# A change to a kernel

A Trainium2 kernel in raw Bass. Each change is traced through the code before it is run; then its result is given, and at the end why.

## The inputs

From the reference program:

~~~python
kernel_name = 'mk_gps_d2_gnn_r32_a1d1ba'
~~~

The reference program's inputs, by name, type and shape:

~~~text
x: float32 [3125, 256]
src: int32 [50000]
dst: int32 [50000]
edge_attr_3: float32 [50000, 3]
L0_gnn_W: float32 [256, 256]
L0_gnn_a_src: float32 [8, 32]
L0_gnn_a_dst: float32 [8, 32]
L0_gnn_edge_W: float32 [256, 3]
L0_gnn_edge_b: float32 [256]
L0_gnn_bias: float32 [256]
L0_mix_wq: float32 [256, 256]
L0_mix_wk: float32 [256, 256]
L0_mix_wv: float32 [256, 256]
L0_mix_wo: float32 [256, 256]
L0_mix_bo: float32 [256]
L0_mix_ln_k_g: float32 [64]
L0_mix_ln_k_b: float32 [64]
L0_mix_ln_v_g: float32 [64]
L0_mix_ln_v_b: float32 [64]
L0_ffn_gate_w: float32 [256, 8]
L0_ffn_gate_b: float32 [8]
L0_ffn_w1: float32 [8, 256, 1024]
L0_ffn_b1: float32 [8, 1024]
L0_ffn_w2: float32 [8, 1024, 256]
L0_ffn_b2: float32 [8, 256]
L1_gnn_W1: float32 [256, 512]
L1_gnn_att_src1: float32 [4, 128]
L1_gnn_att_dst1: float32 [4, 128]
L1_gnn_b1: float32 [512]
L1_gnn_W2: float32 [512, 256]
L1_gnn_att_src2: float32 [1, 256]
L1_gnn_att_dst2: float32 [1, 256]
L1_gnn_b2: float32 [256]
L1_mix_W_qkv: float32 [256, 384]
L1_mix_W_out: float32 [128, 256]
L1_mix_b_out: float32 [256]
L1_ffn_router_w: float32 [32, 256]
L1_ffn_router_b: float32 [32]
L1_ffn_W1: float32 [32, 256, 64]
L1_ffn_b1: float32 [32, 64]
L1_ffn_W2: float32 [32, 64, 256]
L1_ffn_b2: float32 [32, 256]
~~~

## The kernel

This version passes the check below. Parts that the changes do not touch are left out, as marked.

~~~python
from contextlib import ExitStack
import concourse.bass as bass
from concourse import mybir
F32 = mybir.dt.float32
BF16 = mybir.dt.bfloat16
I32 = mybir.dt.int32
FP8 = mybir.dt.float8e4
ALU = mybir.AluOpType
ACT = mybir.ActivationFunctionType
AX = mybir.AxisListType.X
P = 128
N = 3125
D = 256
E = 50000
NT = -(-N // P)
NLAST = N - (NT - 1) * P
NPAD = NT * P
U = 5
EB = 256
NB = -(-E // EB)
W = NB + NT - 1
SUB = EB // P
WS = W * SUB
WC = 2
WP = W // WC
# ... lines 26 to 28 left out
H0, DH0 = 8, 32
# ... lines 30 to 36 left out
ENC_ROWS = 3 * (3 * 3 + 1)
WSP = 448
C0, C1, C2 = 16, 32, 112
ROW0 = H0 * (DH0 + 1)
# ... lines 41 to 50 left out
TERMS_AT = NT * 3 * (D + H0) // 2
PEN_AT = {H0: 9900, H1: 10300, 1: 3100}
# ... lines 53 to 99 left out
def aligned(engine, first, last):
    return engine.bass.Fori(first, last, engines=[engine.engine], head_slot={engine.engine: 0})
# ... lines 102 to 112 left out
def norm_tiles(st):
    T = {"stats": st.sbuf("ln_stats", [P, NT, 6])}
    for n in ("total", "gap", "within", "mean", "gap2", "within2", "var", "std", "rstd", "shift"):
        T[n] = st.sbuf("ln_" + n, [P, NT])
    return T
def chunk_moments(dve, step, K, T, c, s_var):
    part = slice(c * U, (c + 1) * U)
    stats = T["stats"]
# ... lines 121 to 123 left out
    dve.tensor_tensor(T["total"][:, part], stats[:, part, 1], stats[:, part, 4], ALU.add)
    dve.tensor_tensor(T["gap"][:, part], stats[:, part, 1], stats[:, part, 4], ALU.subtract)
    step(dve.tensor_tensor(T["within"][:, part], stats[:, part, 2], stats[:, part, 5], ALU.add))
    dve.tensor_scalar(T["mean"][:, part], T["total"][:, part], 0.5, None, ALU.mult)
    dve.tensor_tensor(T["gap2"][:, part], T["gap"][:, part], T["gap"][:, part], ALU.mult)
    step(dve.tensor_scalar(T["within2"][:, part], T["within"][:, part], 1.0 / D, None, ALU.mult))
    dve.scalar_tensor_tensor(T["var"][:, part], T["gap2"][:, part], 0.25, T["within2"][:, part], ALU.mult, ALU.add).then_inc(s_var, 1)
def chunk_invert(dve, step, T, c, s_std, s_rstd):
    part = slice(c * U, (c + 1) * U)
    dve.wait_ge(s_std, c + 1)
    step(dve.reciprocal(T["rstd"][:, part], T["std"][:, part]))
    dve.scalar_tensor_tensor(T["shift"][:, part], T["mean"][:, part], -1.0, T["rstd"][:, part], ALU.mult, ALU.mult).then_inc(s_rstd, 1)
def chunk_norm(act, K, T, c, s_var, s_std, s_rstd, s_xn):
    part = slice(c * U, (c + 1) * U)
    act.wait_ge(s_var, c + 1)
    act.activation(T["std"][:, part], T["var"][:, part], ACT.Sqrt, bias=K.eps[:, 0:1]).then_inc(s_std, 1)
    act.wait_ge(s_rstd, c + 1)
    for t in range(c * U, (c + 1) * U):
        act.activation(K.xn[:, t, :], K.x[:, t, :], ACT.Identity, scale=T["rstd"][:, t:t + 1], bias=T["shift"][:, t:t + 1]).then_inc(s_xn, 1)
def items_project_l0(prog, K, A):
    with Stage(prog, "items") as st:
        def carve(i):
            rows = K.xn[0:WP, :, :].rearrange("p t d -> p (t d)")[:, i * WC * EB:(i + 1) * WC * EB]
# ... lines 147 to 149 left out
        w = K.al[:, 0:2 * (D + 2 * H0)].rearrange("p (k n) -> p k n", k=2)
# ... lines 151 to 153 left out
        T = norm_tiles(st)
# ... lines 155 to 162 left out
        w_col = st.sbuf("w_col", [WP, WC])
        w_id = st.sbuf("w_id", [WP, WC])
        passed = K.arena_a[:, 0:W * (NT - 1)].rearrange("p (w t) -> p w t", w=W)
        passed_c = st.sbuf("passed_c", [WP, WC, NT - 1])
        t_f = st.sbuf("t_f", [P, W])
        key_i = st.sbuf("key_i", [P, NT - 1], I32)
        t_c = st.sbuf("t_c", [WP, WC])
        t_first = st.sbuf("t_first", [WP, WC])
        b_col = st.sbuf("b_col", [WP, WC, 3], I32)
        b_f = st.sbuf("b_f", [WP, WC])
        gsrc = st.sbuf("gsrc", [WP, WC, EB], I32)
        gdst = st.sbuf("gdst", [WP, WC, EB], I32)
        past = W * (NT - 1) + E0 * CAP * D // P // 4
        gattr = K.arena_a[0:WP, past:past + WC * 3 * EB].rearrange("p (c a e) -> p c a e", c=WC, a=3)
        attr_rest = K.arena_a[0:WP, past + 1536:past + 3072].rearrange("p (c a e) -> p c a e", c=WC, a=3)
        attr_parts = K.arena_a[0:WP, past + 3072:past + 3072 + WC * 10 * EB // 2].bitcast(BF16).rearrange("p (c k e) -> p c k e", c=WC, k=10)
# ... lines 179 to 184 left out
        clip = st.sbuf("clip", [WP, WC, EB], BF16)
        place = st.sbuf("place", [WP, WC, EB], BF16)
# ... lines 187 to 190 left out
        last = carve(9)
# ... lines 192 to 199 left out
        ps_total = ps_edge[:, 0, 4 * WP:4 * WP + NT - 1]
        ps_blk = ps_edge[:, 2, 0:4 * NBP].rearrange("p (c s n) -> p c s n", c=2, s=SUB)
        ps_turn = ps_edge[:, :, 0:4 * WP].rearrange("p r (c n) -> p r c n", n=WP)
        ps_x = st.psum("ps_x", [P, 2, 512])
        ps_h = st.psum("ps_h", [P, HR, 512])
        s_w, s_mul, s_wa, s_var, s_std, s_rstd = (st.sem(n) for n in ("w", "mul", "wa", "var", "std", "rstd"))
        s_xn, s_across, s_xt, s_h, s_hout, s_adout, s_one, s_table = (
# ... lines 207 to 219 left out
        s_shift = st.sem("shift")
        s_pen = st.sem("pen")
        s_turn = st.sem("turn")
        s_turned = st.sem("turned")
        s_srcf = st.sem("srcf")
        s_zero = st.sem("zero")
        s_parts = st.sem("parts")
# ... lines 227 to 232 stand in the diff
            sp.dma_start(edges[:, :], dst.rearrange("b e -> (b e)").rearrange("(p j) -> p j", p=P)).then_inc(s_edges, 16)
            sp.dma_start(blk_i, K.src_s.rearrange("(c p) e -> p c e", c=2)).then_inc(s_blk, 16)
            sp.dma_start(w[:, :, 0:D], A["g0_wt"].rearrange("(k p) n -> p k n", p=P)).then_inc(s_w, 16)
            load_rows(sp, s_w, att[:, 0, :], A["g0_as"])
            load_rows(sp, s_w, att[:, 1, :], A["g0_ad"])
            sp.dma_start(K.x[:, 0:NT - 1, :], x[0:(NT - 1) * P, :].rearrange("(t p) d -> p t d", p=P)).then_inc(s_x, 16)
            sp.wait_ge(s_xpad, 2)
            sp.dma_start(K.x[0:NLAST, NT - 1, :], x[(NT - 1) * P:N, :]).then_inc(s_x, 16)
            sp.wait_ge(s_zero, 1)
            zrows = K.slots.rearrange("s d -> (s d)").rearrange("(q p j) -> q p j", q=4, p=P)
            for q in range(4):
# ... lines 244 to 249 stand in the diff
            sp.wait_ge(s_shift, 48)
            sp.dma_start(key_prev[:, :, :], key_flat[0:WS * P].rearrange("(c p e) -> p c e", c=WC, p=WP)).then_inc(s_rows, 16)
            sp.dma_start(key_next[:, :, :], key_flat[2:2 + WS * P].rearrange("(c p e) -> p c e", c=WC, p=WP)).then_inc(s_rows, 16)
# ... lines 253 to 258 stand in the diff
            sp.dma_start(K.pen[0:WS * P].rearrange("(c p e) -> p c e", c=WC, p=WP), pen[:, :, :]).then_inc(s_store, 16)
# ... lines 260 to 275 stand in the diff
            sp.wait_ge(s_table, 16 * 2 * (NT // U))
        @block.scalar
        def _(act):
            def out(t):
                act.wait_ge(s_h, t + 1)
# ... lines 281 to 293 stand in the diff
            for t in range(NT):
                if t + 2 < NT:
                    norm(t + 2)
                act.wait_ge(s_across, t + 1)
                act.activation(K.xn_t[:, :, t * P:(t + 1) * P], ps_x[:, t % 2, 0:D].rearrange("p (k n) -> p k n", k=2), ACT.Copy).then_inc(s_xt, 1)
# ... lines 299 to 304 stand in the diff
            pool.memset(zeros[:, :], 0.0).then_inc(s_zero, 1)
            pool.memset(K.tab0[:, :, :].rearrange("p t (h r) -> p (t h) r", r=R)[:, :, DH0:R], 1.0).then_inc(s_one, 1)
            pool.iota(w_row[:, :], [[EB, W]], base=EB, channel_multiplier=0, allow_small_or_imprecise_dtypes=True).then_inc(s_const, 1)
            pool.iota(w_col[:, :], [[EB * WP, WC]], base=EB, channel_multiplier=EB, allow_small_or_imprecise_dtypes=True).then_inc(s_const, 1)
            pool.iota(w_id[:, :], [[WP, WC]], base=0, channel_multiplier=1, allow_small_or_imprecise_dtypes=True).then_inc(s_const, 1)
            pool.iota(t_step[:, :], [[EB, NT - 1]], base=EB, channel_multiplier=0, allow_small_or_imprecise_dtypes=True).then_inc(s_const, 1)
            pool.iota(K.iota_row[:, :], [[1, P]], base=0, channel_multiplier=0, allow_small_or_imprecise_dtypes=True).then_inc(s_const, 1)
            pool.iota(K.iota_part[:, :], [[0, 1]], base=0, channel_multiplier=1, allow_small_or_imprecise_dtypes=True).then_inc(s_const, 1)
# ... lines 313 to 325 left out
        def _(dve):
# ... lines 327 to 333 left out
            dve.memset(K.eps[:, :], LN_EPS)
# ... lines 335 to 344 left out
            step(dve.tensor_tensor(passed_c[:, :, :], w_col[:, :].unsqueeze(2).broadcast_to([WP, WC, NT - 1]),
                              key_t[0:WP, :].unsqueeze(1).broadcast_to([WP, WC, NT - 1]), ALU.is_gt))
# ... lines 347 to 354 left out
            dve.wait_ge(s_w, 16 * 3)
            for a in range(2):
                dve.tensor_tensor(att_w[:, a, :, :], w[:, :, 0:D], att[:, a, :].unsqueeze(1).broadcast_to([P, 2, D]), ALU.mult).then_inc(s_mul, 1)
            for a in range(2):
                dve.wait_ge(s_mul, a + 1)
                dve.tensor_reduce(w[:, :, D + a * H0:D + (a + 1) * H0], att_w[:, a, :, :].rearrange("p k (h d) -> p k h d", h=H0),
                                  AX, ALU.add).then_inc(s_wa, 1)
# ... lines 362 to 369 stand in the diff
                                   key_t[:, :].unsqueeze(1).broadcast_to([P, W, NT - 1]), ALU.is_gt))
            dve.wait_ge(s_gather, 16 * 5 * WC)
            dve.tensor_copy(src_f[:, :, :], gsrc[:, :, :]).then_inc(s_srcf, 1)
            step(dve.tensor_copy(dst_f[:, :, :], gdst[:, :, :]))
            for c in range(WC):
                ins = dve.tensor_scalar(rel[:, c, :], dst_f[:, c, :], t_first[:, c:c + 1], None, ALU.subtract)
            ins.then_inc(s_srcf, 1)
# ... lines 377 to 392 left out
            dve.wait_ge(s_blkout, 1)
            dve.wait_ge(s_rows, 32)
            dve.tensor_tensor(last[:, :, :], key[:, :, :], key_next[:, :, :], ALU.not_equal).then_inc(s_srcf, 1)
# ... lines 396 to 399 left out
            part_step = Steps(dve, s_parts)
            part_step(dve.memset(attr_parts[:, :, 9, :], 1.0))
            split3(part_step, [attr_parts[:, :, 3 * k:3 * k + 3, :] for k in range(3)], gattr, [attr_rest, attr_rest])
# ... lines 403 to 412 left out
        def _(pe):
# ... lines 414 to 417 left out
            def turn(r, rows):
                pe.wait_ge(s_srcf, r + 1)
                for c in range(WC):
                    for s in range(SUB):
                        ins = pe.transpose(ps_turn[:, r, c * SUB + s, :], rows[:, c, s * P:(s + 1) * P], K.ident[0:WP, 0:WP])
                ins.then_inc(s_turn, 1)
            def project(t):
                pe.wait_ge(s_xt, t + 1)
                if t >= HR:
                    pe.wait_ge(s_hout, t - HR + 1)
                for k in range(2):
                    ins = pe.matmul(ps_h[:, t % HR, 0:D + 2 * H0], lhsT=K.xn_t[:, k, t * P:(t + 1) * P], rhs=w[:, k, :],
# ... lines 430 to 435 left out
            ins.then_inc(s_blkps, 1)
            pe.wait_ge(s_wa, 2)
            for t in range(NT):
                pe.wait_ge(s_xn, t + 1)
                if t >= 2:
                    pe.wait_ge(s_xt, t - 1)
                pe.transpose(ps_x[:, t % 2, 0:P], xn[:, t % XR, 0:P], K.ident[:, :])
                pe.transpose(ps_x[:, t % 2, P:D], xn[:, t % XR, P:D], K.ident[:, :]).then_inc(s_across, 1)
                if t >= 1:
                    project(t - 1)
                if t == 6:
                    turn(0, src_f)
                    turn(1, rel)
                if t == 15:
                    pe.wait_ge(s_blkout, 1)
                    turn(2, last)
            project(NT - 1)
def order_edges(prog, K, A):
    SLOTS = NB * EB
    L = SLOTS // P
    dst = A["dst"].rearrange("b e -> (b e)")
    with Stage(prog, "order") as st:
        here = K.xn[:, 0:2, :].rearrange("p t d -> p (t d)")[:, 0:L].bitcast(I32)
        after = K.xn[:, 2:4, :].rearrange("p t d -> p (t d)")[:, 0:L].bitcast(I32)
        falls = K.xn[:, 4:6, :].rearrange("p t d -> p (t d)")[:, 0:L]
        fall = st.sbuf("fall", [P, 1])
        flag = st.sbuf("flag", [P, 1], I32)
# ... lines 463 to 604 left out
def early_terms(K):
    n = 2 * SUB * H0
    fits = (SRC_AT - WS * H0) // n
# ... lines 608 to 610 left out
    return (K.al[:, WS * H0:WS * H0 + fits * n], K.arena_a[:, far:far + more * n],
            K.xn[:, :, :].rearrange("p t d -> p (t d)")[:, free:])
def near_parts(K):
    near = K.arena_a[:, 0:NT * 3 * (D + H0) // 2].bitcast(BF16).rearrange("p (t c d) -> p t c d", t=NT, c=3)
    return near, [near[:, :, c, :].rearrange("p t (h r) -> p t h r", h=H0) for c in range(3)]
def linear_attention_l0(prog, K, A):
    with Stage(prog, "mix0") as st:
        GS, QR = 2 * SUB, 3
# ... lines 619 to 621 left out
        rows = flat[:, U * 2 * D:U * 2 * D + QR * GS * (ROW0 + H0)].rearrange("p (q k r) -> p q k r", q=QR, k=GS)
        terms = [home.rearrange("p (g k h) -> p g k h", k=GS, h=H0) for home in early_terms(K)]
# ... lines 624 to 637 left out
        R = ENC_ROWS
        near_h = near_parts(K)[1]
        by_head = [part[:, :, :, 0:DH0] for part in near_h]
        feats = K.tab0[:, :, :].rearrange("p t (h r) -> p t h r", h=H0)[:, :, :, 0:DH0]
        home = NT * 3 * (D + H0) // 2
        temps = [flat[:, n * U * D:(n + 1) * U * D] for n in range(2)] + [K.arena_a[:, home + n * U * D:home + (n + 1) * U * D] for n in range(2)]
        temps = [temp.rearrange("p (t h d) -> p t h d", t=U, h=H0) for temp in temps]
# ... lines 645 to 648 left out
        rest = st.sbuf("rest", [P, NT, H0])
# ... lines 650 to 655 left out
        s_w, s_kv, s_kvout, s_dve, s_cen, s_sq, s_var, s_std, s_norm = (
            st.sem(n) for n in ("w", "kv", "kvout", "dve", "cen", "sq", "var", "std", "norm"))
        s_wkv = st.sem("wkv")
        bias = st.sbuf("bias", [P, 2, D])
        s_bias = st.sem("bias")
# ... lines 661 to 663 left out
        def _(sp):
# ... lines 665 to 673 left out
            load_rows(sp, s_bias, bias[:, 0, :], A["g0_b"])
            load_rows(sp, s_bias, bias[:, 1, :], A["m0_bo"])
            for g in range(EARLY0):
                q = g % QR
                sp.wait_ge(s_gath[q], gathered[q] + 16 * GS * (g // QR + 1))
                sp.dma_start(K.edge_h0[g * GS * P:(g + 1) * GS * P, :].rearrange("(k p) r -> p k r", p=P),
                             rows[:, q, :, 0:ROW0]).then_inc(s_kept[q], 16)
                sp.dma_start(home_of[g], rows[:, q, :, ROW0:ROW0 + H0]).then_inc(s_kept[q], 16)
# ... lines 682 to 684 left out
        def _(pool):
            st.clear_stale(pool)
            for g in range(EARLY0):
# ... lines 688 to 690 left out
                for k in range(GS):
                    pool.indirect_dma_start(rows[:, q, k, :], None, K.table0[:, :],
# ... lines 693 to 723 left out
        def _(act):
# ... lines 725 to 729 left out
            for c in range(NT // U):
# ... lines 731 to 734 left out
                act.wait_ge(s_var, c + 1)
                act.activation(gstd[:, :], gsq[:, :], ACT.Sqrt, scale=1.0 / MD, bias=K.eps[:, 0:1]).then_inc(s_std, 1)
# ... lines 737 to 743 left out
            for u in range(NT // U):
                t = slice(u * U, (u + 1) * U)
# ... lines 746 to 753 left out
        def _(dve):
# ... lines 755 to 757 left out
            step(dve.tensor_tensor(bias[:, 0, :], bias[:, 0, :], bias[:, 1, :], ALU.add))
            for c in range(NT // U):
# ... lines 760 to 770 left out
                ins = dve.tensor_tensor(x_c, x_c, bias[:, 0, :].unsqueeze(1).broadcast_to([P, U, D]), ALU.add)
# ... lines 772 to 774 left out
                dve.tensor_reduce(gsq[:, :], square[:, :, :].rearrange("p t (g d) -> p (t g) d", d=MD), AX, ALU.add).then_inc(s_var, 1)
                dve.wait_ge(s_std, c + 1)
# ... lines 777 to 797 left out
            def upper(u):
                t = slice(u * U, (u + 1) * U)
                dve.wait_ge(s_round, u + 1)
                dve.tensor_tensor(temps[u % 4], feats[:, t], by_head[0][:, t], ALU.subtract).then_inc(s_rest, 1)
            def lower(u):
                t = slice(u * U, (u + 1) * U)
# ... lines 804 to 813 left out
            split3(step, [near_h[c][:, :, :, DH0] for c in range(3)], K.att_n[:, :, H0:2 * H0], [rest[:, :, :]] * 2)
# ... lines 815 to 827 left out
def edge_scores_l0(prog, K, A):
    H, C = H0, C0
    with Stage(prog, "score0") as st:
        G, Q, U2, QR = 2, 5, 2, 6
        GS = G * SUB
        R = ENC_ROWS
# ... lines 834 to 837 left out
        enc = flat[:, WS * H:WS * H + U2 * SUB * ROW0].rearrange("p (u n) -> p u n", u=U2)
        U3 = 3
        prod = flat[:, WS * H + U2 * SUB * ROW0:WS * H + (U2 + U3) * SUB * ROW0].rearrange("p (u n) -> p u n", u=U3)
# ... lines 841 to 843 left out
        rows = K.arena_b[:, 0:QR * GS * (ROW0 + H)].rearrange("p (q k r) -> p q k r", q=QR, k=GS)
# ... lines 845 to 848 left out
        s_hot, s_fin, s_copied, s_one, s_en, s_hd, s_enc, s_prod, s_red = (
# ... lines 850 to 869 left out
        def _(sp):
            def load(g):
# ... lines 872 to 878 left out
                sp.dma_start(attr[:, q, :], bass.AP(tensor=K.attr_parts.tensor, offset=g * (G * EB), ap=[[0, 3], [W * EB, R // 3], [1, G * EB]])).then_inc(s_load[q], 16)
            def keep(n):
                g, q = EARLY0 + n, n % QR
                sp.wait_ge(s_gath[q], gathered[q] + 16 * GS * (n // QR + 1))
                sp.dma_start(K.edge_h0[g * GS * P:(g + 1) * GS * P, :].rearrange("(k p) r -> p k r", p=P),
                             rows[:, q, :, 0:ROW0]).then_inc(s_kept[q], 16)
# ... lines 885 to 899 left out
        def _(pool):
            st.clear_stale(pool)
            for n in range(late):
# ... lines 903 to 906 left out
                for k in range(GS):
                    pool.indirect_dma_start(rows[:, q, k, :], None, K.table0[:, :],
                                            bass.IndirectOffsetOnAxis(ap=K.src_blk[:, g * GS + k:g * GS + k + 1], axis=0)).then_inc(s_gath[q], 16)
        @block.tensor
        def _(pe):
            pe.sem_inc(s_hd, G * Q)
            pe.wait_ge(s_one, 1)
            with aligned(pe, 0, turns) as i:
                for q in range(Q):
                    g = i * Q + q
                    pe.wait_ge(s_hot, g + 1)
                    for m in range(G):
                        w = g * G + m
                        window = pe.value_load(K.window[0:1, bass.ds(w, 1)], min_val=0, max_val=NT - 1)
                        edges = [slice(m * EB + s * P, m * EB + (s + 1) * P) for s in range(SUB)]
# ... lines 922 to 931 left out
        def _(act):
# ... lines 933 to 938 left out
            def sources(n):
# ... lines 940 to 943 left out
                act.activation(terms[:, g * GS * H:(g + 1) * GS * H].rearrange("p (s h) -> p s h", h=H), rows[:, q, :, ROW0:ROW0 + H], ACT.Copy).then_inc(s_copied, 1)
# ... lines 945 to 966 left out
        def _(dve):
# ... lines 968 to 972 left out
            def product(w):
# ... lines 974 to 977 left out
                dve.tensor_tensor(prod[:, w % U3, :].rearrange("p (s d) -> p s d", s=SUB), enc[:, m, :].rearrange("p (s d) -> p s d", s=SUB),
                                  ps_hd[:, m, :, 0:ROW0], ALU.mult).then_inc(s_prod, 1)
# ... lines 980 to 985 left out
            dve.memset(enc.rearrange("p u (k r) -> p (u k) r", r=DH0 + 1)[:, :, DH0:DH0 + 1], 1.0).then_inc(s_one, 1)
# ... lines 987 to 1021 left out
def store_rows(queue, K, kept, first, rows, count, s_free):
    Q = rows.shape[1]
    for n in range(count):
        q = n % Q
        queue.wait_ge(K.gath[q], K.gathered[q] + 16 * SUB * (n // Q + 1))
        queue.dma_start(kept[(first + n) * EB:(first + n + 1) * EB, :].rearrange("(s p) r -> p s r", p=P),
                        rows[:, q, :, :]).then_inc(s_free[q], 16)
    for q in range(Q):
        queue.wait_ge(s_free[q], 16 * len(range(q, count, Q)))
# ... lines 1031 to 1033 left out
def edge_scores_l1(prog, K, name, H, C, RW, table, kept, A):
    with Stage(prog, name) as st:
# ... lines 1036 to 1070 left out
        if H == 1:
            bias = K.al[:, 2048:2048 + 2 * D].rearrange("p (a d) -> p a d", a=2)
            mix_at = (ps_t[:, 0:D], ps_n[:, 1, 0:D])
            s_bias, s_biased, s_mix, s_mixed = (st.sem(n) for n in ("bias", "biased", "mix", "mixed"))
        block = st.block()
        @block.sync
        def _(sp):
            if H == 1:
                load_rows(sp, s_bias, bias[:, 0, :], A["g1_b2"])
                load_rows(sp, s_bias, bias[:, 1, :], A["m1_bo"])
# ... lines 1081 to 1098 left out
        def _(pe):
            pe.sem_inc(s_mm, QL)
            for h in range(H):
                ins = pe.transpose(ps_t[0:NT, h * P:(h + 1) * P], K.att_n[:, :, H + h], K.ident[:, :])
# ... lines 1103 to 1136 left out
        def _(dve):
# ... lines 1138 to 1153 left out
            def turn(i, head=False):
                for q in range(QL):
                    mask(i, q)
                    if q:
                        total(i, q - 1)
                    elif not head:
                        total(i - 1, QL - 1)
# ... lines 1161 to 1164 left out
            split3(step, [src_terms[:, c, :, :] for c in range(3)], K.att_n[:, :, 0:H].rearrange("p t h -> p h t"), [rest[:, r, :, :] for r in range(2)])
# ... lines 1166 to 1189 left out
            if H == 1:
                dve.wait_ge(s_bias, 32)
                dve.tensor_tensor(bias[:, 0, :], bias[:, 0, :], bias[:, 1, :], ALU.add).then_inc(s_biased, 1)
                dve.wait_ge(s_biased, 1)
                for c in range(NT // U):
                    t = slice(c * U, (c + 1) * U)
                    ins = dve.tensor_tensor(K.x[:, t, :], K.x[:, t, :], bias[:, 0, :].unsqueeze(1).broadcast_to([P, U, D]), ALU.add)
# ... lines 1197 to 1204 left out
def segment_softmax(prog, K, name, H, C, keep_max=None, RW=0, table=None, kept=None, A=None):
# ... lines 1206 to 1208 left out
    with Stage(prog, name) as st:
        al = K.al[:, 0:WSP * H].rearrange("p (s h) -> p s h", h=H)
        turn = K.xn[:, :, :].rearrange("p t d -> p (t d)")[:, 0:WSP * H]
# ... lines 1212 to 1224 left out
        s_turn, s_score, s_step, s_end, s_endrow = (st.sem(n) for n in ("turn", "score", "step", "end", "endrow"))
# ... lines 1226 to 1231 left out
        mixed = NT if H == H0 else 0
# ... lines 1233 to 1237 left out
        blanks = K.slots1.shape[0] // (4 * P) if H == H0 else 0
# ... lines 1239 to 1258 left out
        def _(pe):
            def mix(first, last):
                for t in range(first, last):
# ... lines 1262 to 1326 left out
        def _(dve):
# ... lines 1328 to 1337 left out
            for d, (out, reset, data, last) in enumerate(((run[:, :], pen_p, score[:, :], L - 1),
# ... lines 1339 to 1341 left out
                dve.tensor_copy(ends[:, d, 0:1], whole[:, last:last + 1]).then_inc(s_end, 1)
# ... lines 1343 to 1345 left out
                order = slice(None) if d == 0 else slice(None, None, -1)
# ... lines 1347 to 1354 left out
            if mixed:
                for c in range(NT // U):
                    t = slice(c * U, (c + 1) * U)
# ... lines 1358 to 1364 left out
def aggregate(prog, K, name, H, RW, table, kept, acc, extra):
    X = extra.shape[2]
    B = 1 if RW <= 512 else 2
    part = -(-(RW + X) // B)
    with Stage(prog, name) as st:
# ... lines 1370 to 1383 left out
        s_ready, s_act, s_sum, s_acc, s_pad, s_one, s_away, s_clear = (
# ... lines 1385 to 1420 left out
        def _(act):
            def one_hot(w):
                for s in range(SUB):
                    ins = act.activation(away[:, w % 2, s, :], K.iota_row[:, :], ACT.Abs, bias=K.rel_col[:, w * SUB + s:w * SUB + s + 1], scale=-1.0)
# ... lines 1425 to 1428 left out
                act.activation(hot[:, w % QH, :, :], away[:, w % 2, :, :], ACT.Relu, bias=one[:, 0:1], scale=-1.0).then_inc(s_act, 1)
            none = K.eps[:, 0:1].unsqueeze(2).broadcast_to([P, half, acc.shape[2]])
            act.activation(acc[:, 0:half, :], none, ACT.Copy, scale=0.0).then_inc(s_clear, 1)
            if by_act:
                act.wait_ge(s_one, 1)
# ... lines 1434 to 1461 left out
        def _(dve):
# ... lines 1463 to 1479 left out
            if by_act:
                dve.memset(one[:, :], 1.0).then_inc(s_one, 1)
            same = K.eps[:, 0:1].unsqueeze(2).broadcast_to([P, NT - half, acc.shape[2]])
# ... lines 1483 to 1498 left out
def aggregate_l0(prog, K):
    H, acc = H0, K.acc0
    R = DH0 + 1
    with Stage(prog, "sum0") as st:
        Q, J = 10, 20
        al = K.al[:, 0:WS * H].rearrange("p (s h) -> p s h", h=H)
        rows = K.xn[:, :, :].rearrange("p t d -> p (t d)")[:, 0:Q * SUB * ROW0].rearrange("p (q s r) -> p q s r", q=Q, s=SUB)
        hot = st.sbuf("hot", [P, Q, SUB, P])
        none = st.sbuf("none", [P, ROW0])
# ... lines 1508 to 1523 left out
        def _(act):
            act.wait_ge(s_none, 1)
            for t in range(NT):
                end = act.value_load(K.tile_end[0:1, t:t + 1], min_val=1, max_val=W)
                act.wait_ge(s_sum, end + Q)
                act.activation(acc[:, t, :], ps[:, t % BANKS, 0:ROW0], ACT.Copy).then_inc(s_out, 1)
                act.wait_ge(s_out, t + 1)
                if t + BANKS < NT:
                    act.activation(ps[:, t % BANKS, 0:ROW0], none[:, :], ACT.Copy).then_inc(s_free, 1)
# ... lines 1533 to 1536 left out
        def _(pe):
            pe.sem_inc(s_sum, Q)
            pe.wait_ge(s_none, 1)
            for u in range(BANKS):
                ins = pe.matmul(ps[:, u, 0:ROW0], lhsT=K.ident[:, :], rhs=none[:, :], start=True, stop=True)
            ins.then_inc(s_free, BANKS)
            with aligned(pe, 0, turns) as i:
                for j in range(J):
# ... lines 1545 to 1551 left out
                    for s in range(SUB):
                        ins = pe.matmul(ps[:, bass.ds(banks[j % 4], 1), 0:ROW0].rearrange("p a c -> p (a c)"), lhsT=hot[:, q, s, :], rhs=rows[:, q, s, :],
# ... lines 1554 to 1571 left out
def first_best(dve, step, logits, bias, code, EX, tmp, best, hot, pick):
    shape = [P, NT, EX]
    step(dve.tensor_tensor(logits, logits, bias.unsqueeze(1).broadcast_to(shape), ALU.add))
# ... lines 1575 to 1587 left out
def finish_route_l0(prog, K, A):
    FAR = 1.0e6
    with Stage(prog, "route0") as st:
        acc = K.acc0[:, :, :].rearrange("p t (h r) -> p t h r", r=DH0 + 1)
        den, rden = st.sbuf("den", [P, NT, H0]), st.sbuf("rden", [P, NT, H0])
        T = norm_tiles(st)
# ... lines 1594 to 1600 left out
        logits, tmp, hot, before, placed = (st.sbuf(n, [P, NT, E0]) for n in ("logits", "tmp", "hot", "before", "placed"))
# ... lines 1602 to 1606 left out
        s_joined, s_var, s_std, s_rstd, s_xn, s_turn, s_xt = (st.sem(n) for n in ("joined", "var", "std", "rstd", "xn", "turn", "xt"))
# ... lines 1608 to 1659 left out
        def _(act):
            for c in range(chunks):
                chunk_norm(act, K, T, c, s_var, s_std, s_rstd, s_xn)
# ... lines 1663 to 1668 left out
        def _(dve):
# ... lines 1670 to 1676 left out
            for c in range(chunks):
                t = slice(c * U, (c + 1) * U)
                part, xc = acc[:, t, :, 0:DH0], K.x[:, t, :].rearrange("p t (h d) -> p t h d", h=H0)
                step(dve.tensor_tensor(part, part, rden[:, t, :].unsqueeze(3).broadcast_to([P, U, H0, DH0]), ALU.mult))
                dve.tensor_tensor(xc, xc, part, ALU.add).then_inc(s_joined, 1)
                dve.wait_ge(s_joined, c + 1)
                chunk_moments(dve, step, K, T, c, s_var)
                chunk_invert(dve, step, T, c, s_std, s_rstd)
# ... lines 1685 to 1713 left out
def experts_l0(prog, K, A):
# ... lines 1715 to 1717 left out
    with Stage(prog, "moe0") as st:
# ... lines 1719 to 1739 left out
        s_stored = [st.sem(f"stored{q}") for q in range(QR)]
# ... lines 1741 to 1747 left out
        def _(sp):
# ... lines 1749 to 1753 left out
            def store_hot(g):
                sp.wait_ge(s_hot, g + 1)
                sp.dma_start(K.hots[g * P:(g + 1) * P, :], hot_bits[:, g % QR, :]).then_inc(s_stored[g % QR], 16)
# ... lines 1757 to 1771 left out
            for q in range(QR):
                sp.wait_ge(s_stored[q], 16 * len(range(q, groups, QR)))
# ... lines 1774 to 1799 left out
        def _(act):
# ... lines 1801 to 1803 left out
            with act.Fori(0, E0) as e:
                act.wait_ge(s_t, e + 1)
                act.activation(xs_t[:, :, 0:CAP], ps_t[:, :, 0:CAP], ACT.Copy).then_inc(s_xt, 1)
                for c in range(FC):
                    act.wait_ge(s_h, e * FC + c + 1)
                    act.activation(h_t[:, c, 0:CAP], ps_h[:, c % 2, 0:CAP], ACT.Relu, bias=b1[:, bass.ds(e * FC + c, 1)]).then_inc(s_ht, 1)
        @block.vector
        def _(dve):
# ... lines 1812 to 1820 left out
            def one_hots(e):
                for g in share[e]:
                    dve.wait_ge(s_edge[g % QR], 16 * (g // QR + 1))
                    if g >= QR:
                        dve.wait_ge(s_stored[g % QR], 16 * (g // QR))
# ... lines 1826 to 1844 left out
def join_project_l1(prog, K, A):
# ... lines 1846 to 1848 left out
    with Stage(prog, "join0") as st:
# ... lines 1850 to 1858 left out
        total, gap, within, mean, gap2, within2, var, std, rstd, shift = (
            st.sbuf(n, [P, NT]) for n in ("total", "gap", "within", "mean", "gap2", "within2", "var", "std", "rstd", "shift"))
# ... lines 1861 to 1866 left out
        s_w, s_wa, s_dve, s_one, s_mul, s_scaled, s_var, s_std, s_rstd = (
            st.sem(n) for n in ("w", "wa", "dve", "one", "mul", "scaled", "var", "std", "rstd"))
# ... lines 1869 to 1881 left out
        def _(pool):
            st.clear_stale(pool)
            for t in range(NT):
                pool.indirect_dma_start(y[:, t, :], None, K.y_slots, bass.IndirectOffsetOnAxis(ap=K.slot_from[:, t:t + 1], axis=0)).then_inc(s_y[t // U], 16)
                if t == U - 1:
                    pool.memset(row.rearrange("p u (h r) -> p (u h) r", r=R)[:, :, DH1:R], 1.0).then_inc(s_one, 1)
# ... lines 1888 to 1913 left out
        def _(act):
# ... lines 1915 to 1919 left out
            def root(c):
                part = slice(c * U, (c + 1) * U)
                act.wait_ge(s_var, c + 1)
                act.activation(std[:, part], var[:, part], ACT.Sqrt, bias=K.eps[:, 0:1]).then_inc(s_std, 1)
            def out(t):
# ... lines 1925 to 1930 left out
                act.activation(K.att_n[:, t, 0:2 * H1], ps_a[:, t % 2, 0:2 * H1], ACT.Copy).then_inc(s_att, 1)
            def norm(c):
                root(c)
                act.wait_ge(s_rstd, c + 1)
                for t in range(c * U, (c + 1) * U):
                    act.activation(K.xn[:, t, :], K.x[:, t, :], ACT.Identity, scale=rstd[:, t:t + 1], bias=shift[:, t:t + 1]).then_inc(s_xn, 1)
# ... lines 1937 to 1939 left out
            act.wait_ge(s_one, 1)
# ... lines 1941 to 1952 left out
        def _(dve):
# ... lines 1954 to 1963 left out
            def moments(c):
                part = slice(c * U, (c + 1) * U)
# ... lines 1966 to 1974 left out
                dve.scalar_tensor_tensor(var[:, part], gap2[:, part], 0.25, within2[:, part], ALU.mult, ALU.add).then_inc(s_var, 1)
            def invert(c):
                part = slice(c * U, (c + 1) * U)
                dve.wait_ge(s_std, c + 1)
                step(dve.reciprocal(rstd[:, part], std[:, part]))
                dve.scalar_tensor_tensor(shift[:, part], mean[:, part], -1.0, rstd[:, part], ALU.mult, ALU.mult).then_inc(s_rstd, 1)
# ... lines 1981 to 1993 left out
def linear_attention_l1(prog, K, A):
    KD = LH * LD
    with Stage(prog, "mix1") as st:
# ... lines 1997 to 2068 left out
        def _(act):
# ... lines 2070 to 2073 left out
            act.activation(k_t, k_t, ACT.Exp, bias=low[:, 0:1], accum_out=ksum[:, 0:1]).then_inc(s_exp, 1)
# ... lines 2075 to 2079 left out
        def _(dve):
# ... lines 2081 to 2094 left out
            for h in range(LH):
                b = slice(h * LD, (h + 1) * LD)
# ... lines 2097 to 2104 left out
def self_weights(dve, act_exp, step, K, acc_den, kept, has, H, t):
    own, m, top, f1, f2, u, den = (t[n] for n in ("own", "m", "top", "f1", "f2", "u", "den"))
    shape = [P, NT, H]
    step(dve.tensor_tensor(own, K.att_n[:, :, 0:H], K.att_n[:, :, H:2 * H], ALU.add))
# ... lines 2109 to 2124 left out
def middle_l1(prog, K, A):
    R = DH1 + 1
    HW = H1 * DH1
    with Stage(prog, "mid1") as st:
# ... lines 2129 to 2144 left out
        s_one, s_weights = st.sem("one"), st.sem("weights")
# ... lines 2146 to 2165 left out
        def _(pool):
            st.clear_stale(pool)
            pool.memset(h2[:, :, D:D + 1], 1.0).then_inc(s_one, 1)
# ... lines 2169 to 2197 left out
        def _(act):
# ... lines 2199 to 2201 left out
            act.wait_ge(s_one, 1)
            def out(t):
                act.wait_ge(s_h, t + 1)
                act.activation(h2[:, t, 0:D], ps_h[:, t % 2, 0:D], ACT.Copy).then_inc(s_tab, 1)
                act.activation(K.att_n[:, t, 0:2], ps_h[:, t % 2, D:D + 2], ACT.Copy).then_inc(s_att, 1)
            act.wait_ge(s_w, 64)
            for t in range(NT):
# ... lines 2209 to 2211 left out
                for k in range(4):
                    ins = act.activation(g_t[:, t % 2, k, :], ps_g[:, t % 2, k * P:(k + 1) * P], ACT.Gelu, bias=b1[:, k:k + 1])
# ... lines 2214 to 2244 left out
def finish_route_l1(prog, K, A):
    with Stage(prog, "route1") as st:
# ... lines 2247 to 2249 left out
        T = norm_tiles(st)
# ... lines 2251 to 2260 left out
        upto, before, placed = (K.arena_b[:, k * WIDE:(k + 1) * WIDE].rearrange("p (t e) -> p t e", e=E1) for k in range(3))
# ... lines 2262 to 2270 left out
        s_var, s_std, s_rstd, s_xn, s_turn, s_xt = (st.sem(n) for n in ("var", "std", "rstd", "xn", "turn", "xt"))
# ... lines 2272 to 2317 left out
        def _(act):
# ... lines 2319 to 2321 left out
            for c in range(chunks):
                chunk_norm(act, K, T, c, s_var, s_std, s_rstd, s_xn)
# ... lines 2324 to 2327 left out
        def _(dve):
# ... lines 2329 to 2333 left out
            for c in range(chunks):
# ... lines 2335 to 2340 left out
                chunk_moments(dve, step, K, T, c, s_var)
                chunk_invert(dve, step, T, c, s_std, s_rstd)
# ... lines 2343 to 2374 left out
def experts_l1(prog, K, A):
    with Stage(prog, "moe1") as st:
# ... lines 2377 to 2388 left out
        s_b, s_zero, s_one, s_t, s_xt, s_h, s_ht, s_y, s_yb = (st.sem(n) for n in ("b", "zero", "one", "t", "xt", "h", "ht", "y", "yb"))
# ... lines 2390 to 2401 left out
        def _(pe):
# ... lines 2403 to 2421 left out
            def turn(i, head=False, tail=False):
                for q in range(Q):
                    if q + 1 < Q:
                        turn_rows(i, q + 1)
                    elif not tail:
                        turn_rows(i + 1, 0)
                    up(i, q)
                    if q:
                        down(i, q - 1)
                    elif not head:
                        down(i - 1, Q - 1)
            pe.sem_inc(s_h, Q)
            pe.sem_inc(s_y, Q)
            pe.wait_ge(s_one, 1)
# ... lines 2436 to 2442 left out
        def _(act):
# ... lines 2444 to 2451 left out
            def turn(i, tail=False):
                for q in range(Q):
                    j = i * Q + q
                    if q + AHEAD < Q:
                        load(i, q + AHEAD)
                    elif not tail:
                        load(i + 1, q + AHEAD - Q)
                    expert = act.value_load(K.expert_at[0:1, bass.ds(j, 1)], min_val=0, max_val=E1 - 1)
                    act.wait_ge(s_h, j + 1 + Q)
                    act.wait_ge(s_y, j + 1)
                    act.activation(h_t[0:F1, q, :], ps_h[0:F1, q % U2, 0:P], ACT.Relu, bias=b1[:, bass.ds(expert, 1)]).then_inc(s_ht, 1)
# ... lines 2463 to 2466 left out
        def _(dve):
# ... lines 2468 to 2478 left out
            def turn(i, tail=False):
                for q in range(Q):
                    if q + 1 < Q:
                        turned(i, q + 1)
                    elif not tail:
                        turned(i + 1, 0)
                    if isinstance(i, int) and i * Q + q == 0:
                        continue
                    back = (i, q - 1) if q else (i - 1, Q - 1)
                    result(*back, stored=not (isinstance(i, int) and back[0] == 0))
# ... lines 2489 to 2492 left out
            dve.memset(h_t[F1:F1 + 1, :, :], 1.0).then_inc(s_one, 1)
# ... lines 2494 to 2536 left out
def stages(prog, K, A, out):
# ... lines 2538 to 2541 left out
    segment_softmax(prog, K, "soft0", H0, C0, A=A)
# ... lines 2543 to 2560 left out
def build(nc, A, out):
    with ExitStack() as stack:
        prog = Program(nc, stack)
        K = Keep()
        K.x = prog.sbuf("x", [P, NT, D])
        K.xn = prog.sbuf("xn", [P, NT, D])
        K.xn_t = prog.sbuf("xn_t", [P, 2, NPAD])
        K.ident = prog.sbuf("ident", [P, P])
        K.iota_row = prog.sbuf("iota_row", [P, P])
        K.iota_part = prog.sbuf("iota_part", [P, 1])
        K.eps = prog.sbuf("eps", [P, 1])
        K.enc_rows = prog.sbuf("enc_rows", [ENC_ROWS, D], BF16)
        K.src_col = prog.sbuf("src_col", [P, WS], I32)
        K.rel_col = prog.sbuf("rel_col", [P, WS])
        K.last_col = prog.sbuf("last_col", [P, WS])
        K.hi_col = prog.sbuf("hi_col", [P, WS], BF16)
        K.window = prog.sbuf("window", [P, W], I32)
        K.bank = prog.sbuf("bank", [P, 3, W], I32)
        K.tile_end = prog.sbuf("tile_end", [P, NT], I32)
        K.src_s = prog.dram("src_s", [NB, EB], I32)
        K.dst_s = prog.dram("dst_s", [NB, EB], I32)
        K.attr_s = prog.dram("attr_s", [3 * NB, EB])
        K.pair_a, K.pair_b = (prog.dram(f"pair_{n}", [NB * EB, 2], I32) for n in "ab")
        K.attr_a, K.attr_b = (prog.dram(f"attr_{n}", [NB * EB, 3]) for n in "ab")
        K.slots1 = prog.dram("slots1", [T1 * P, D])
        K.y_slots1 = prog.dram("y_slots1", [T1 * P, D])
        K.expert_at = prog.sbuf("expert_at", [P, T1], I32)
        K.slots = prog.dram("slots", [E0 * CAP, D])
        K.key_flat = prog.dram("key_flat", [WS * P + 2])
        K.attr_parts = prog.dram("attr_parts", [ENC_ROWS // 3, W * EB], BF16)
        K.edge_rows = prog.dram("edge_rows", [W // 2, 2 * 2 * EB], BF16)
        K.pen = prog.dram("pen", [WSP * P + 1], BF16)
        K.table0 = prog.dram("table0", [NPAD, ROW0 + H0])
        K.edge_h0 = prog.dram("edge_h0", [NB * EB, ROW0])
        K.arena_a = prog.sbuf("arena_a", [P, NT * 526])
        K.arena_b = prog.sbuf("arena_b", [P, NT * H0 * (DH0 + 1)])
        K.tab0 = K.arena_b[:, :].rearrange("p (t r) -> p t r", t=NT)
        K.acc0 = K.arena_a[:, 0:NT * H0 * (DH0 + 1)].rearrange("p (t r) -> p t r", t=NT)
        K.al = prog.sbuf("al", [P, WSP * (2 * H1 + 1)])
        K.src_blk = K.al[:, SRC_AT:SRC_AT + NB * SUB].bitcast(I32)
        K.slot_to = prog.sbuf("slot_to", [P, NT], I32)
        K.slot_from = prog.sbuf("slot_from", [P, NT], I32)
        K.gate = prog.sbuf("gate", [P, NT])
        K.y_slots = prog.dram("y_slots", [E0 * CAP, D])
        K.table1 = prog.dram("table1", [NPAD, H1 * (DH1 + 1)])
        K.table2 = prog.dram("table2", [NPAD, D + 1])
        K.hots = prog.dram("hots", [W // 2 * P, 2 * EB], BF16)
        K.picks = prog.dram("picks", [P, WS * (NT + 3) // 2], BF16)
        K.kept1 = prog.dram("kept1", [len(STAGED) * EB, H1 * (DH1 + 1)])
        K.kept2 = prog.dram("kept2", [len(STAGED) * EB, D + 1])
        width = H1 * (DH1 + 1) + H1 + 1
        K.acc1 = K.arena_a[:, 0:NT * (width + width % 2)].rearrange("p (t c) -> p t c", t=NT)
        K.acc2 = K.arena_a[:, 0:NT * (D + 3)].rearrange("p (t c) -> p t c", t=NT)
        K.tab2 = K.arena_b[:, 0:NT * (D + 1)].rearrange("p (t c) -> p t c", t=NT)
        K.att_n = prog.sbuf("att_n", [P, NT, 2 * H0])
        K.mix = prog.sbuf("mix", [P, 2, D])
        K.gath = [nc.alloc_semaphore(f"gath{q}") for q in range(8)]
        K.gathered = [0] * 8
        stages(prog, K, A, out)
def kernel(**inputs):
# ... lines 2621 to 2629 left out
    A = {
# ... lines 2631 to 2633 left out
        "attr": padded(a["edge_attr_3"], 0).T.reshape(3 * NB, EB),
        "pair": _np.stack([padded(a["src"], 0), padded(a["dst"], NPAD + P)], 1), "attr_rows": padded(a["edge_attr_3"], 0),
        "g0_wt": a[g0 + "W"].T, "g0_as": a[g0 + "a_src"].reshape(1, -1), "g0_ad": a[g0 + "a_dst"].reshape(1, -1),
        "g0_enc": _np.tile(_np.concatenate([a[g0 + "edge_W"].T] * 3 + [a[g0 + "edge_b"].reshape(1, -1)]), (3, 1)), "g0_b": a[g0 + "bias"].reshape(1, -1),
        "m0_wq": a[m0 + "wq"], "m0_wkt": a[m0 + "wk"].T, "m0_wvt": a[m0 + "wv"].T, "m0_wot": a[m0 + "wo"].T,
# ... lines 2639 to 2647 left out
        "m1_wqt": a[m1 + "W_qkv"][:, 0:LH * LD].T, "m1_wkv": a[m1 + "W_qkv"][:, LH * LD:], "m1_wo": a[m1 + "W_out"],
        "m1_bo": a[m1 + "b_out"].reshape(1, -1),
        "f1_rwt": a[f1 + "router_w"].T, "f1_rb": a[f1 + "router_b"].reshape(1, -1),
# ... lines 2651 to 2654 left out
        "f1_b1": a[f1 + "b1"].reshape(E1, F1).T,
# ... lines 2656 to 2666 left out
~~~

## The check

Each version is built for the chip and then run in the instruction-level simulator with its race detector on. The run must end, and the outputs must be finite and agree with the reference within bounds. A version can fail by a data race, a semaphore race, a deadlock, NaN or inf, wrong values, a read of memory that it has not written, or a refusal by the build. The simulator fills memory that was never written with NaN and refuses most reads of bytes that still belong to an earlier tile.

## Change 1, to the kernel above

~~~diff
--- before.py
+++ after.py
@@ -227,6 +227,8 @@
         s_stored = st.sem("stored")
         s_blk, s_blkf, s_blkps, s_blkout = (st.sem(n) for n in ("blk", "blkf", "blkps", "blkout"))
         key_flat = K.key_flat
+        def store_part(queue, k):
+            queue.dma_start(K.attr_parts[k].rearrange("(c p e) -> p c e", c=WC, p=WP), attr_parts[:, :, k, :]).then_inc(s_stored, 16)
         block = st.block()
         @block.sync
         def _(sp):
@@ -244,6 +246,16 @@
                 sp.dma_start(zrows[q], zeros[:, :]).then_inc(s_store, 16)
             sp.dma_start(key_flat[0:1].unsqueeze(0), guard[:, :]).then_inc(s_shift, 16)
             sp.dma_start(key_flat[1 + WS * P:2 + WS * P].unsqueeze(0), guard[:, :]).then_inc(s_shift, 16)
+            sp.wait_ge(s_one, 1)
+            def store_table(c):
+                t = slice(c * U, (c + 1) * U)
+                out = K.table0[c * U * P:(c + 1) * U * P, :].rearrange("(t p) r -> p t r", p=P)
+                sp.wait_ge(s_adout, (c + 1) * U)
+                sp.dma_start(out[:, :, ROW0:ROW0 + H0], K.att_n[:, t, 0:H0]).then_inc(s_table, 16)
+                sp.wait_ge(s_hout, (c + 1) * U)
+                sp.dma_start(out[:, :, 0:ROW0], K.tab0[:, t, :]).then_inc(s_table, 16)
+            for c in range(3):
+                store_table(c)
             sp.wait_ge(s_gather, 16 * 5 * WC)
             sp.wait_ge(s_key, 1)
             sp.dma_start(key_flat[1:1 + WS * P].rearrange("(c p e) -> p c e", c=WC, p=WP), key[:, :, :]).then_inc(s_shift, 16)
@@ -253,6 +265,8 @@
             sp.wait_ge(s_key, 2)
             planes = K.edge_rows.rearrange("g (m a e) -> (g m) a e", m=2, a=2)
             sp.dma_start(planes[:, 0, :].rearrange("(c p) e -> p c e", c=WC), clip[:, :, :]).then_inc(s_store, 16)
+            for c in range(3, NT // U):
+                store_table(c)
             sp.wait_ge(s_key, 3)
             sp.dma_start(planes[:, 1, :].rearrange("(c p) e -> p c e", c=WC), place[:, :, :]).then_inc(s_store, 16)
             sp.wait_ge(s_pen, 2)
@@ -260,16 +274,8 @@
             sp.dma_start(K.pen[WS * P:WSP * P].rearrange("(p j) -> p j", p=P), pen_tail[:, 0:WSP - WS]).then_inc(s_store, 16)
             sp.dma_start(K.pen[WSP * P:WSP * P + 1].unsqueeze(0), pen_tail[0:1, WSP - WS:]).then_inc(s_store, 16)
             sp.wait_ge(s_parts, 6)
-            for k in range(ENC_ROWS // 3):
-                sp.dma_start(K.attr_parts[k].rearrange("(c p e) -> p c e", c=WC, p=WP), attr_parts[:, :, k, :]).then_inc(s_stored, 16)
-            sp.wait_ge(s_one, 1)
-            for c in range(NT // U):
-                t = slice(c * U, (c + 1) * U)
-                out = K.table0[c * U * P:(c + 1) * U * P, :].rearrange("(t p) r -> p t r", p=P)
-                sp.wait_ge(s_adout, (c + 1) * U)
-                sp.dma_start(out[:, :, ROW0:ROW0 + H0], K.att_n[:, t, 0:H0]).then_inc(s_table, 16)
-                sp.wait_ge(s_hout, (c + 1) * U)
-                sp.dma_start(out[:, :, 0:ROW0], K.tab0[:, t, :]).then_inc(s_table, 16)
+            for k in range(0, ENC_ROWS // 3, 2):
+                store_part(sp, k)
             sp.wait_ge(s_stored, 16 * (ENC_ROWS // 3))
             sp.wait_ge(s_store, 16 * 9)
             sp.wait_ge(s_x, 32)
@@ -281,13 +287,19 @@
                 act.activation(K.att_n[:, t, :], ps_h[:, t % HR, D:D + 2 * H0], ACT.Copy).then_inc(s_adout, 1)
                 act.activation(K.tab0[:, t, :].rearrange("p (h r) -> p h r", r=R)[:, :, 0:DH0],
                                ps_h[:, t % HR, 0:D].rearrange("p (h d) -> p h d", d=DH0), ACT.Copy).then_inc(s_hout, 1)
+            def deviations(c):
+                part = slice(c * U, (c + 1) * U)
+                act.wait_ge(s_var, c + 1)
+                act.activation(T["std"][:, part], T["var"][:, part], ACT.Sqrt, bias=K.eps[:, 0:1]).then_inc(s_std, 1)
             def norm(t):
+                if t % U == 2 and t + U < NT:
+                    deviations(t // U + 1)
+                if t % U == 0:
+                    act.wait_ge(s_rstd, t // U + 1)
                 if t >= XR:
                     act.wait_ge(s_across, t - XR + 1)
                 act.activation(xn[:, t % XR, :], K.x[:, t, :], ACT.Identity, scale=T["rstd"][:, t:t + 1], bias=T["shift"][:, t:t + 1]).then_inc(s_xn, 1)
-            act.wait_ge(s_var, NT // U)
-            act.activation(T["std"][:, :], T["var"][:, :], ACT.Sqrt, bias=K.eps[:, 0:1]).then_inc(s_std, NT // U)
-            act.wait_ge(s_rstd, NT // U)
+            deviations(0)
             act.wait_ge(s_one, 1)
             norm(0)
             norm(1)
@@ -299,6 +311,9 @@
                 if t >= 1:
                     out(t - 1)
             out(NT - 1)
+            act.wait_ge(s_parts, 6)
+            for k in range(1, ENC_ROWS // 3, 2):
+                store_part(act, k)
         @block.gpsimd
         def _(pool):
             st.clear_stale(pool)
@@ -362,8 +377,9 @@
             dve.wait_ge(s_x, 32)
             for c in range(NT // U):
                 chunk_moments(dve, step, K, T, c, s_var)
-            for c in range(NT // U):
-                chunk_invert(dve, step, T, c, s_std, s_rstd)
+                if c != 1:
+                    chunk_invert(dve, step, T, max(0, c - 1), s_std, s_rstd)
+            chunk_invert(dve, step, T, NT // U - 1, s_std, s_rstd)
             dve.wait_ge(s_blkps, 1)
             dve.tensor_copy(K.src_blk.rearrange("e (c p s) -> e c p s", c=2, s=SUB), ps_blk.rearrange("e c s p -> e c p s")).then_inc(s_blkout, 1)
             step(dve.tensor_tensor(passed[:, :, :], w_row[:, :].unsqueeze(2).broadcast_to([P, W, NT - 1]),
~~~

### Trace

1. Hunks, in order.
 - `store_part(queue, k)`: a helper storing plane k of `attr_parts` to `K.attr_parts[k]`, +16 on `s_stored`.
 - sp: `wait_ge(s_one, 1)` and `store_table` for chunks 0..2 move ahead of the `key_flat` store; these touch `K.att_n`, `K.tab0`, `K.table0`, `s_adout`, `s_hout`, `s_table`.
 - sp: `store_table` for chunks 3, 4 goes after the `clip` store, before `wait_ge(s_key, 3)`.
 - sp: the old table block leaves; sp stores only even k.
 - act: one whole-row Sqrt becomes `deviations(c)`, +1 on `s_std` each, called before the loop and from `norm(t)` when `t % U == 2`; `norm` waits on `s_rstd` when `t % U == 0`.
 - act: after `out(NT - 1)`, waits `s_parts` 6 and stores odd k.
 - dve: moments and inverts interleave.

2. Constants. NT = 25, U = 5, so 5 chunks. NB = 196, W = 220, WP = 110, ENC_ROWS = 30, so 10 planes.

3. Do the split plane stores keep their counts? Even k gives 5 stores on sp, odd k gives 5 on act, together 160. The only printed wait is sp's `s_stored, 16 * (ENC_ROWS // 3)` = 160, the full total, so no partial mix from the two queues can meet it. Both issuers wait `s_parts` 6, as the old store did. SP and ACT are both HWDGE issuers, so an act DMA is legal. DRAM planes with different k are disjoint.

4. Table stores: 5 chunks × 2 × 16 = 160, matching `16 * 2 * (NT // U)`. Each waits `s_adout` and `s_hout` at (c+1)·5, the same guards as before. The ones column of `tab0` is guarded by `s_one`, now waited earlier but still before the first store.

5. Does moving chunks 0..2 ahead of the key store close a cycle through `turn(2, last)`? Chunk 2 needs `s_hout` 15, so `out(14)`, which act runs in its trip 15. That requires `s_across` 16 and `s_h` 15. PE at t = 15 issues the transposes (`s_across` 16) and then `project(14)` before `if t == 15`. So these counts do not depend on `turn(2)`. Then sp stores the key, loads `key_next`, and dve writes `last`. No cycle from that move alone. Chunks 3 and 4 need `s_hout` 25, beyond `turn(2)`, but `key_next` has been issued by then. The printed feeders of `last` are `s_blkout` and `s_rows`, neither needing `s_key` 3.

6. Dve order in the changed loop:
 - c = 0: moments 0, then `c != 1`, invert max(0, -1) = 0.
 - c = 1: moments 1 only.
 - c = 2: moments 2, invert 1.
 - c = 3: moments 3, invert 2.
 - c = 4: moments 4, invert 3.
 - afterwards invert 4.
 Every chunk is inverted once, in order, so `s_rstd` c+1 names the right chunk. Invert c waits `s_std` c+1.

7. Act order. `deviations(0)` waits `s_var` 1, giving `s_std` 1. `norm(0)` waits `s_rstd` 1, met by invert 0. Later calls: `deviations(1)` in `norm(2)`, `deviations(2)` in `norm(7)`, `deviations(3)` in `norm(12)`, `deviations(4)` in `norm(17)`. At t = 22, 27 < 25 is false, so none. `norm(t + 2)` runs in loop trip t, so `deviations(3)` sits in trip 10 and `deviations(4)` in trip 15. Each trip also ends behind `act.wait_ge(s_across, t + 1)`.

8. First trips. Trip 0 runs `norm(2)`: `s_var` 2 is met by moments 1, and `s_std` becomes 2. Trip 3 runs `norm(5)`, waiting `s_rstd` 2: dve has moments 2 then invert 1 with `s_std` 2, met. Trip 5 runs `norm(7)`: `s_var` 3, `s_std` becomes 3. Dve passes invert 2, runs moments 4 and reaches invert 3, where `dve.wait_ge(s_std, c + 1)` asks for 4. That needs act's trip 10, which lies behind trip 9's wait for `s_across` 10.

9. Can PE deliver `s_across` 10? PE runs t = 0..6 with `s_xn` and `s_xt` from act. At t = 6 it issues the transposes (`s_across` 7) and `project(5)`, then
 `if t == 6: turn(0, src_f)`, whose first line is `pe.wait_ge(s_srcf, r + 1)`, that is `s_srcf` >= 1.
 Only afterwards can t = 7 raise `s_across` to 8.

10. Who raises `s_srcf` to 1? The printed increment is `dve.tensor_copy(src_f[:, :, :], gsrc[:, :, :]).then_inc(s_srcf, 1)`. In the dve program it stands after the whole moment/invert block, after `wait_ge(s_blkps, 1)`, the `passed` compare and the `s_gather` wait. Could a left-out line raise it earlier? The count 1 stands for `src_f` itself, written by this copy, and the next turn expects 2 from `rel` just behind it; no printed line suggests another increment. Dve executes its stream in order, so the copy cannot pass the blocked wait of invert 3.

11. Cycle, with values. Dve waits `s_std` >= 4 (value 3). Its setter is act's `deviations(3)` in trip 10. Act finishes trip 6 (`s_across` 7, `out(5)` with `s_h` 6 from `project(5)`) and stops in trip 7 at `s_across` >= 8 at the latest (value 7). Its setter is PE at t = 7. PE waits `s_srcf` >= 1 (value 0). Its setter is dve behind invert 3. Nothing in this ring depends on DMA timing.

12. Did the old order have this ring? There act's single Sqrt gave `s_std` 5 before `norm(0)`, so all inverts finished with no PE progress, and dve then went on to `src_f`. The new text makes the later Sqrts depend on PE progress while PE's t = 6 turn depends on dve having finished all of them.

13. Remaining places. Scale and bias slices: `norm` reads chunk t//5 after `s_rstd` t//5+1, and `shift` carries that increment. The `rstd` write precedes `shift` through `step`. No race seen. Sp also stalls, at `s_adout` 10 in `store_table(1)`, since only `out(0)`..`out(5)` ran; this is a consequence.

14. Weighing. Counts, planes and slices of the changed text close. The ring dve → act → PE → dve is met on every schedule, before any output is produced. Forecast: the run would stop in the `items` stage with dve, act and PE waiting on each other, a deadlock. Forecast: the run would stop in the first stage with dve, act and PE waiting on each other, a deadlock.

Verdict before the run: it deadlocks (chance of passing: 3 in 100).

### Result

The version deadlocked.

~~~text
DeadlockException: Deadlock detected!
simulate(): machine quiescent with 30 timeline(s) still parked — deadlock:
  core 0 I-1018: parked on SemWait { wait: SyncWait { sync_type: semaphore, id: 155, ant_name: Some("items_srcf"), wait_mode: sem_ge_imm, wait_value: Some(1), wait_reg: None }, receive_overhead_ns: 29 }
  core 0 I-1195: parked on SemWait { wait: SyncWait { sync_type: semaphore, id: 96, ant_name: Some("barrier_Pool_Activation_PE_DVE_SP_gather"), wait_mode: sem_ge_imm, wait_value: Some(4), wait_reg: None }, receive_overhead_ns: 8 }
  core 0 I-423: parked on SemWait { wait: SyncWait { sync_type: semaphore, id: 136, ant_name: Some("items_adout"), wait_mode: sem_ge_imm, wait_value: Some(10), wait_reg: None }, receive_overhead_ns: 0 }
  core 0 I-523: parked on SemWait { wait: SyncWait { sync_type: semaphore, id: 132, ant_name: Some("items_across"), wait_mode: sem_ge_imm, wait_value: Some(8), wait_reg: None }, receive_overhead_ns: 8 }
[cut]
~~~

## Why change 1 failed

Another version passed the same check. Against the failing version:

~~~diff
--- before.py
+++ after.py
@@ -459,13 +459,12 @@
                 pe.transpose(ps_x[:, t % 2, P:D], xn[:, t % XR, P:D], K.ident[:, :]).then_inc(s_across, 1)
                 if t >= 1:
                     project(t - 1)
-                if t == 6:
+                if t == 17:
                     turn(0, src_f)
                     turn(1, rel)
-                if t == 15:
-                    pe.wait_ge(s_blkout, 1)
-                    turn(2, last)
             project(NT - 1)
+            pe.wait_ge(s_blkout, 1)
+            turn(2, last)
 def order_edges(prog, K, A):
     SLOTS = NB * EB
     L = SLOTS // P
~~~

The message parks one instruction on `items_srcf` >= 1, which is the PE wait in `turn(0, src_f)` under `if t == 6:`. It parks another on `items_across` >= 8, likely ScalarE's loop trip 7, and one on `items_adout` >= 10, sp in `store_table(1)`. VectorE's wait is in the cut part. It is likely `dve.wait_ge(s_std, c + 1)` with c = 3.

`s_std` 4 comes from `deviations(3)`, called in `norm(12)` in trip 10. Trips 7 to 9 first need `s_across` 8 to 10. PE has given 7 and waits for the `src_f` copy, which stands behind `chunk_invert` 3 and 4 in VectorE's stream. Before the change, one Sqrt raised `s_std` by `NT // U` ahead of `norm(0)`, which protected the same `if t == 6:`.

The repair's `if t == 17:` cures it. `deviations(4)` runs in trip 15 before that trip's `s_across` wait, so 15 increments suffice, and PE has given 18. `turn(2, last)` moves to the end, which keeps it behind turns 0 and 1.

The rule comes from the code: the waits form a cycle over in-order streams. The Trainium skill's page "Debugging Trainium Hangs" lists unsatisfiable semaphore waits as a cause of hangs, so a chip should hang too (not run).

The trace in hindsight. The forecast was right. Steps 8 to 11 decided it: VectorE at `s_std` 4, ScalarE at `s_across` 8 with value 7, PE at `s_srcf` 1 with value 0. The message confirms the PE wait, the `s_across` wait and step 13's `s_adout` 10. VectorE's own wait is not in the printed part. Step 10 rested on left-out lines for there being no earlier `s_srcf` increment; the parked wait for 1 settles that. Step 5's finding that moving the table stores makes no cycle fits the passing version, which keeps those stores, but that version also moves `turn(2, last)` to the end, so it does not test the step with that turn at t = 15. The only other stall named, sp's, was called a consequence; that version ends without it.

To carry over. In carrying this over: when one up-front computation is split into pieces issued inside another engine's pipelined loop, find the loop trip that issues each piece, and check that no engine feeding those trips waits, before it has fed them all, for work queued behind the consumer of a later piece.
